# A change to a kernel

A Trainium2 kernel in Tile. Each change is traced through the code before it is run; then its result is given, and at the end why.

## The inputs

The reference program's inputs, by name, type and shape:

~~~text
x: float32 [8, 128, 512]
itok_B_2_6: int32 [8]
itok_B_3_7: int32 [8]
itok_Bx16_0_63: int32 [8, 16]
itok_B_207_1644: int32 [8]
itok_B_0_7: int32 [8]
L0_cond_W_gate: float32 [1376, 512]
L0_cond_W_up: float32 [1376, 512]
L0_cond_W_down: float32 [512, 1376]
L0_cond_A_gate: float32 [1, 16, 16, 512]
L0_cond_B_gate: float32 [1, 16, 1376, 16]
L0_cond_A_up: float32 [1, 16, 16, 512]
L0_cond_B_up: float32 [1, 16, 1376, 16]
L0_cond_A_down: float32 [1, 16, 16, 1376]
L0_cond_B_down: float32 [1, 16, 512, 16]
L0_ffn_base_W: float32 [512, 512]
L0_ffn_router_W: float32 [8, 512]
L0_ffn_lora_A: float32 [8, 512, 16]
L0_ffn_lora_B: float32 [8, 16, 512]
L1_cond_A: float32 [8, 512, 16]
L1_cond_B: float32 [8, 16, 512]
L1_ffn_A: float32 [8, 16, 512]
L1_ffn_B: float32 [8, 512, 16]
L1_ffn_Wr: float32 [8, 512]
L1_ffn_br: float32 [8]
L2_cond_Wq: float32 [4096, 512]
L2_cond_Wk: float32 [1024, 512]
L2_cond_Wv: float32 [1024, 512]
L2_cond_Wo: float32 [512, 4096]
L2_cond_q_norm_w: float32 [128]
L2_cond_k_norm_w: float32 [128]
L2_cond_k_cache: float32 [64, 32, 8, 128]
L2_cond_v_cache: float32 [64, 32, 8, 128]
L2_ffn_W: float32 [512, 512]
L2_ffn_b: float32 [512]
L2_ffn_A: float32 [512, 32]
L2_ffn_Bmat: float32 [32, 512]
L2_ffn_LiMEs: float32 [8, 32]
L3_cond_W: float32 [512, 512]
L3_cond_Wr: float32 [8, 512]
L3_cond_A: float32 [8, 16, 512]
L3_cond_B: float32 [8, 512, 16]
L3_ffn_A_w: float32 [512, 512]
L3_ffn_B_w: float32 [512, 512]
L3_ffn_Wq_w: float32 [16, 512]
L3_ffn_keys: float32 [64, 16]
~~~

## The kernel

This version passes the check below. Parts that the changes do not touch are left out, as marked.

~~~python
import itertools
import math
from contextlib import ExitStack
from types import SimpleNamespace
import concourse.bass as bass
import concourse.tile as tile
from concourse import bass_isa, mybir
from concourse._compat import with_exitstack
F32 = mybir.dt.float32
I32 = mybir.dt.int32
AF = mybir.ActivationFunctionType
ALU = mybir.AluOpType
AX = mybir.AxisListType
PSUM = bass.MemoryType.PSUM
P = 128
NB = 8
NT = NB * P
D = 512
DC = D // P
TG = NT // 512
FF = 1376
NF = (FF + P - 1) // P
HQ, HK, HD = 32, 8, 128
L = 512
LK = L + P
NQ = 8
GK = HK // NQ
REP = HQ // HK
# ... lines 29 to 33 left out
TWO_PI = 2.0 * math.pi
# ... lines 35 to 40 left out
def forward(ctx: ExitStack, tc: tile.TileContext, a: dict, out: bass.AP):
    nc = tc.nc
    pe, act, dve, pool, sp = nc.tensor, nc.scalar, nc.vector, nc.gpsimd, nc.sync
    def mm(o, lhsT, rhs, start, stop):
        pe.matmul(o, lhsT, rhs, start=start, stop=stop)
    const = ctx.enter_context(tc.tile_pool(name="const", bufs=1))
    xpool = ctx.enter_context(tc.tile_pool(name="xpool", bufs=1))
    ypool = ctx.enter_context(tc.tile_pool(name="ypool", bufs=1))
    c1 = ExitStack()
    ew = c1.enter_context(tc.tile_pool(name="ew", bufs=2, side="right"))
    ex = {"sm": c1.enter_context(tc.tile_pool(name="sm", bufs=2, side="right"))}
# ... lines 52 to 57 stand in the diff
    st = cg.enter_context(tc.tile_pool(name="st", bufs=2))
    def gate_weights(f, by=sp, parts=(slice(0, DC),)):
        fw = min(P, FF - f * P)
        fs = slice(f * P, f * P + fw)
        ws = [st.tile([P, DC, P], F32, tag="w" + n, name=f"w{n}_{f}") for n in "gu"]
        for cs in parts:
            for n, w in zip("gu", ws):
                by.dma_start(w[:, cs, :fw], a[f"W{n}T"].rearrange("(c p) o -> p c o", p=P)[:, cs, fs])
        return ws
    ids0_i = const.tile([P, NB], I32, tag="lora_ids_i", name="lora_ids_i")
    for c in range(DC):
        for t in (slice(0, 256), slice(256, 512)) if c == 0 else (slice(0, 512),):
            sp.dma_start(x[:, c, t], a["xT"][c * P : (c + 1) * P, t])
        if c == 0:
            first = gate_weights(0, act, (slice(0, 1), slice(1, 2), slice(2, DC)))
        if c == 1:
            sp.dma_start(ids0_i, a["lora_ids"].partition_broadcast(P))
    sp.dma_start(x[:, :, 512:NT], a["xT"].rearrange("(c p) t -> p c t", p=P)[:, :, 512:NT])
# ... lines 76 to 78 left out
    nought = w0.tile([P, NT // 4], F32, tag="tdm", name="nought")
    dve.memset(nought, 0.0)
    ramp = w0.tile([P, P], F32, tag="ramp", name="ramp")
# ... lines 82 to 89 left out
    within32 = w0.tile([P, 32], F32, tag="within32", name="within32")
# ... lines 91 to 103 left out
    ident = const.tile([P, P], F32, tag="ident", name="ident")
    block16 = const.tile([P, 8], F32, tag="block16", name="block16")
    dve.tensor_scalar(block16, eight, p_div16, None, ALU.is_equal)
    def ints(name, n, where=const):
# ... lines 108 to 113 left out
    def rows(name, n, where=const):
# ... lines 115 to 143 left out
    bias3 = const.tile([P, NB, 8], F32, tag="bias3", name="bias3")
# ... lines 145 to 171 left out
    def load_small(dst_pool, name, shape, src, tag=None, bufs=None):
# ... lines 173 to 176 left out
    def chunks(ap):
        return ap.rearrange("(c p) o -> p c o", p=P)
    HB = NB // TG
    def experts(tag, wmr, topk, mult, bias, wB, base, yT, evac, mid_of=None, width=136):
# ... lines 181 to 186 left out
        def mids(g, bank):
            m = sm.tile([P, HB, width], F32, tag="mid", name=f"mid_{tag}_{g}")
            for j in range(HB // 2):
                ps = bank([P, 2, width], f"midp_{tag}_{g}_{j}")
                for i in range(2):
                    t0 = (g * HB + 2 * j + i) * P
# ... lines 193 to 236 left out
        def mix(g, bank):
            pt = bank([P, HB, P], f"midTp_{tag}_{g}")
# ... lines 239 to 267 left out
    with c0:
        psp = c0.enter_context(tc.tile_pool(name="psp", bufs=8, space=PSUM))
# ... lines 270 to 276 left out
        idle = psp.tile([P, NT // 4], F32, tag="mm", name="idle")
        for _ in range(5):
            mm(idle, nought[:, 0:P], nought, True, True)
        Ag, Au = gathered("Ag", D), gathered("Au", D)
        Bg, Bu = gathered("Bg", FF), gathered("Bu", FF)
        Ad, Bd = gathered("Ad", FF), gathered("Bd", D)
# ... lines 283 to 287 left out
                ps = psp.tile([P, 4, P], F32, tag="mm", name=f"{name}_{q}")
# ... lines 289 to 297 left out
        def quarter(j):
            return slice(j * NT // 4, (j + 1) * NT // 4)
        def slot(j):
            return slice(j * 32, (j + 1) * 32)
        def mmq(o, lhsT, rhs, start, stop):
            pe.matmul(o, lhsT, rhs, start=start, stop=stop, skip_group_check=True)
        def bank(name):
            return psp.tile([P, 2, NT // 4], F32, tag="mm", name=name)
# ... lines 306 to 358 left out
        def gates_by_seven(f, A, meanwhile):
# ... lines 360 to 365 left out
            def new(name, g):
                return st.tile([P, NT // 4], F32, tag=f"{name}{g}", name=f"{name}_{f}_{g}", bufs=1)[:fw]
            B = []
            for g in range(TG):
                b11, _, b21, b22 = token_blocks(g)
                t1, t2, t3, t4 = (xs[:, g, k] for k in range(4))
                one, two, six = (bank(f"{n}_{f}_{g}")[:fw] for n in ("g1", "g2", "g6"))
# ... lines 373 to 413 left out
        NH = NF // 2
        wd = []
        def down_loaded():
            for k in range(2):
# ... lines 418 to 425 left out
                wd.append(t)
# ... lines 427 to 438 left out
        def h_sums(g, t, held=lambda: None):
            (b11, b12), (b21, b22) = (
                [h[:, NH * i : NH * (i + 1), quarter(2 * g + j)] for j in range(2)] for i in range(2)
# ... lines 442 to 445 left out
            held((b11, b21, b22, t1, t2, b12, t4))
            kept(dve.tensor_tensor(b12, b22, b12, ALU.subtract))
        kept = tc.keep_in_program_order
        with tc.issue_after(rows_known.ins):
            for g in range(TG):
                token_sums(g)
            A = weight_sums(1, second, dve)
        banks = gates(0, first, lora_in)
        lora_gates(0, banks)
        rot, angles, turn_angles = rotary(tc, rp, w0, lens, part, rows, kept)
        tabled = tables()
        for f in range(1, NF):
# ... lines 458 to 460 left out
            if f == 2:
                down_loaded()
            if f == NF // 2:
                AW = [down_weights(0, wop.tile([P, 3, NH, P], F32, tag="os", name="wds_0"))]
        cg.close()
# ... lines 466 to 471 stand in the diff
                mm(ps, wb1T[:, c, :], wmr1[:, c, :], c == 0, c == DC - 1)
            act.copy(w11, ps)
        tdm = w0.tile([P, NT // 4], F32, tag="tdm", name="tdm")
        def lora_down(AdT):
            ps = bank("td")
            for f in range(NF):
                fw = min(P, FF - f * P)
                for j in range(4):
                    mmq(ps[slot(j), 0, :], AdT[:fw, f, slot(j)], h[:fw, f, quarter(j)], f == 0, f == NF - 1)
            pair_masked(tdm, ps[:, 0, :])
        class Down:
            def __init__(self, g, k):
                self.g, self.k = g, k
                self.even, self.odd = (bank(f"dn_{g}_{k}_{j}") for j in range(2))
                self.p1, self.u = (
                    st.tile([P, NT // 4], F32, tag=n, name=f"{n}_dn_{g}_{k}") for n in ("dp", "du")
# ... lines 488 to 490 left out
            def into(self, o, l, r, start=False):
                for f in range(NH):
                    mmq(o, l[:, f, :], r[:, f, :], start and f == 0, False)
            def begin(self):
                a11, b11 = AW[self.k][0], HB_[self.g][0]
                self.into(self.even[:, 0], a11, b11, True)
                kept(act.copy(self.p1, self.even[:, 0]))
            def go_on(self):
# ... lines 499 to 511 left out
                for (i, j), ps in self.c.items():
                    mmq(ps, wd[self.k][:last, 2 * NH, i * P : (i + 1) * P],
                        h[:last, 2 * NH, quarter(2 * self.g + j)], False, False)
            def lora(self):
                for (i, j), ps in self.c.items():
                    o, q = 2 * self.k + i, 2 * self.g + j
                    mmq(ps, Bd[slot(q), o * P : (o + 1) * P], tdm[slot(q), :], False, True)
            def out(self):
                for (i, j), ps in self.c.items():
                    y = y0[:, 2 * self.k + i, quarter(2 * self.g + j)]
                    if (i, j) == (0, 0):
                        act.copy(y, ps)
# ... lines 524 to 526 left out
            return psp.tile(shape, F32, tag="mm", name=name)
        HB_ = []
        downs = [Down(0, k) for k in range(2)]
        def meanwhile(blocks):
            HB_.append(blocks)
            wT = transposed(wb1, D, "wb1T", tag="AgT")
            downs[0].begin()
            ranks_to_ranks(wT)
            AW.append(down_weights(1, st.tile([P, 3, NH, P], F32, tag="wds", name="wds_1", bufs=1)))
            AT = transposed(Ad, FF, "AdT", tag="Bg")
            downs[1].begin()
            lora_down(AT)
        h_sums(0, ypool.tile([P, 3, NH, NT // 4], F32, tag="y", name="hs_0"), meanwhile)
# ... lines 540 to 545 stand in the diff
        for d in downs:
            d.out()
        turn_angles()
        downs = [Down(1, k) for k in range(2)]
        downs[0].begin()
        downs[0].go_on()
        mids0, route0, mix0, outs0 = experts("l0", wmr0, "probs", 2.0, None, wB0, base0, y0, add_to_x)[:4]
# ... lines 553 to 560 left out
    ww = ctx.enter_context(tc.tile_pool(name="ww", bufs=1))
    psa = ExitStack()
    with psa:
        c2 = psa.enter_context(ExitStack())
        ps_ = psa.enter_context(tc.tile_pool(name="psa", bufs=2, space=PSUM, reuse_waits="tile"))
        sums = nc.dram_tensor("sums", (HQ * NB // REP, REP * P), F32, kind="Internal").ap()
        def small_bank(shape, name):
            return ps_.tile(shape, F32, tag="av", name=name)
        def large_bank(shape, name):
            return ps_.tile(shape, F32, tag="st", name=name, bufs=3)
        att = attention(tc, a, x, ident, lens, kvrow, part, ww, wop, ypool, sums, rot, eps, ps_, c2, chunks, mm)
        l1 = att.scratch([P, DC * P + NT], "l1")
        wa1 = l1[:, 0 : DC * P].rearrange("p (c r) -> p c r", c=DC)
        sp.dma_start(wa1, chunks(a["wa1"]))
        t1 = l1[:, DC * P : DC * P + NT]
        def adapt(g):
            tok = slice(g * 512, (g + 1) * 512)
# ... lines 578 to 581 left out
        mids1, route1, mix1, outs1 = experts(
            "l1", None, None, 16.0, br.unsqueeze(1).to_broadcast([P, NB, 8]), wB1, None, None, add_to_x,
# ... lines 584 to 597 left out
        att.begun(adapted)
# ... lines 599 to 603 left out
        att.first(lambda: mix1(1, small_bank), lambda *o: outs1(1, o, large_bank))
        kept = nc.dram_tensor("kept_x", (P, DC, NT), F32, kind="Internal").ap()
        c1.close()
        cl = ExitStack()
        late = cl.enter_context(tc.tile_pool(name="late", bufs=1, side="right"))
        def bank(tag, shape, name):
            return ps_.tile(shape, F32, tag=tag, name=name, bufs=2 if tag == "av" else 3)
        def room(tag, shape, name):
            return (ypool if tag == "y" else wop).tile(shape, F32, tag=tag, name=name)
        def end_of(in_order):
# ... lines 614 to 620 stand in the diff
        c3 = ExitStack()
        w3 = c3.enter_context(tc.tile_pool(name="w3", bufs=1, reuse_waits="tile"))
        ex["sm"] = c3.enter_context(tc.tile_pool(name="sm3", bufs=2, side="right", reuse_waits="tile"))
        end.open3(w3, ex["sm"])
        end.layer2(y2, bank, do=range(NB - 2, NB))
    redo_i = const.tile([P, 1], I32, tag="redo_i", name="redo_i")
    def sums_checked():
        odd, all_ = (w3.tile([P, HQ * NB], F32, tag=t, name=t) for t in ("odd", "all"))
        sp.dma_start(all_, sums.rearrange("n (a c) -> (n a) c", c=HQ * NB))
# ... lines 630 to 637 left out
    with c3:
        psp = c3.enter_context(tc.tile_pool(name="ps3", bufs=8, space=PSUM, reuse_waits="tile"))
        end.layer3(lambda tag, shape, name: psp.tile(shape, F32, tag="mm", name=name), sums_checked)
    cl.close()
    redo = nc.values_load(redo_i[0:1, 0:1], min_val=0, max_val=1)
    with tc.If(redo > 0):
        sp.dma_start(x, kept)
        y2 = attention_any(tc, a, x, ident, lens, kvrow, part, ww, wop, ypool, eps, rows, chunks, mm)
        with ExitStack() as c3:
            late = c3.enter_context(tc.tile_pool(name="late_a", bufs=1, side="right"))
            w3 = c3.enter_context(tc.tile_pool(name="w3_a", bufs=1))
            ex["sm"] = c3.enter_context(tc.tile_pool(name="sm3_a", bufs=2, side="right"))
            psp = c3.enter_context(tc.tile_pool(name="ps3_a", bufs=8, space=PSUM))
            def bank(tag, shape, name):
                return psp.tile(shape, F32, tag="mm", name=name)
# ... lines 653 to 659 stand in the diff
            end.load_w2()
            end.load_aw()
            end.shifted()
            end.open3(w3, ex["sm"])
            end.layer2(y2, bank)
            end.layer3(bank)
def attention(tc, a, x, ident, lens, kvrow, part, ww, wop, ypool, sums, rot, eps, psa, c2, chunks, mm):
    nc = tc.nc
    pe, act, dve, pool, sp = nc.tensor, nc.scalar, nc.vector, nc.gpsimd, nc.sync
    NC = LK // P
    NP = NB // 2
# ... lines 671 to 675 left out
    hide = ap.tile([P, NB, 4], F32, tag="hide", name="hide")
    dve.tensor_tensor(
        hide,
        kpos.unsqueeze(1).to_broadcast([P, NB, 4]),
        lens.unsqueeze(2).to_broadcast([P, NB, 4]),
# ... lines 681 to 684 left out
    for m in ("k", "q"):
        ws = ap.tile([P, NB, HD], F32, tag="ts" + m, name="ts" + m)
        wx = ap.tile([P, NB, HD], F32, tag="tx" + m, name="tx" + m)
        for dst, w, tr in ((ws, straight[m], "cos"), (wx, crossed[m], "sin")):
            for i in range(2):
                h = slice(i * 64, (i + 1) * 64)
                pool.tensor_tensor(
                    dst[:, :, h], w[:, h].unsqueeze(1).to_broadcast([P, NB, 64]), trig[tr], ALU.mult
# ... lines 693 to 697 left out
    for k in range(4):
        vals.append(ap.tile([P, NC, HD], F32, tag=f"vals{k}", name=f"vals{k}"))
    kvp = c2.enter_context(tc.tile_pool(name="kvp", bufs=2))
    wk = c2.enter_context(tc.tile_pool(name="wk", bufs=2))
    kc = a["k_cache"].rearrange("g s (q h) d -> (g s q) (h d)", q=NQ)
    vc = a["v_cache"].rearrange("g s (q h) d -> (g s q) (h d)", q=NQ)
    steps = [(qd, p) for qd in range(NQ) for p in range(NP)]
    S = {n: {} for n in range(len(steps))}
    turned, turned_new = (
        nc.dram_tensor("turned_" + name, (len(steps), 4, 32, 4, m, 32), F32, kind="Internal").ap()
        for name, m in (("cached", 8), ("new", 2 * REP + 2))
    )
    W, WO = {}, {}
    running = []
    def kept(i):
        return tc.keep_in_program_order(i) if running or i.ins.engine == pool.engine else i
# ... lines 714 to 728 left out
    def weights(qd):
        W[qd] = w = blocks(ww, "q", f"q7_{qd}", KW)
        at = 0
# ... lines 732 to 741 left out
        for _ in ops:
# ... lines 743 to 770 left out
    def tokens(n, tag="xs"):
# ... lines 772 to 777 left out
        if 0 < qd < NQ - 1:
            if not kept_sums:
                late.append(late[0].tile([P, NP, 4, 2, P], F32, tag="yT", name="xs_all"))
# ... lines 781 to 799 left out
        one = psa.tile([P, n], F32, tag="mm", name=f"{name}_one", bufs=3)
        p6, p5, fresh = two()
        six = psa.tile([P, n], F32, tag="mm", name=f"{name}_six", bufs=3)
# ... lines 803 to 827 left out
    def project(n, at={}):
# ... lines 829 to 840 left out
        def copied(ps):
            for to, here in places(0, 0):
                kept(act.copy(to, ps[:, here]))
        S[n].update(q=q, k=k, ssq=wk.tile([P, 2, REP + 1], F32, tag="ssq", name=f"ssq_{n}"))
        def two():
            p6 = psa.tile([P, KW], F32, tag="st", name=f"q_six_{n}", bufs=3)
            return p6, psa.tile([P, KW], F32, tag="mm", name=f"q_five_{n}", bufs=3), True
# ... lines 848 to 860 left out
        for v, here, to in (
            (s["q"][:, 1], slice(0, REP), s["ssq"][:, 1, 0:REP]), (s["k"][:, :, 0], slice(REP, REP + 2), s["ssq"][:, :, REP])
        ):
# ... lines 864 to 915 left out
    def written(dst, t, by=(sp,)):
        for q in range(4):
            kept(by[q % len(by)].dma_start(dst[:, :, q].rearrange("b i m d -> i b m d"), t[32 * q : 32 * q + 32]))
    def turn(n, by=(sp,)):
# ... lines 920 to 941 left out
    def fetch(n):
        s = S[n]
        m = 2 * REP
        src = turned_new[n].rearrange("b i a m d -> (b i) a m d")
# ... lines 946 to 948 left out
    def weigh(n, j, then={}):
        s = S[n]
        b = 2 * steps[n][1] + j
        s["pT", j] = pT = wk.tile([P, NC, REP, P], F32, tag="pT", name=f"pT_{n}_{j}")
        for c in range(NC):
            ps = psa.tile([P, REP * P], F32, tag="st", name=f"st_{n}_{j}_{c}", bufs=3)
# ... lines 955 to 967 left out
    def added(n, j):
        t, u = (wk.tile([P, REP * P], F32, tag=f"part{k}{j * (k == 0)}", name=f"part{k}_{n}_{j}", bufs=1) for k in range(2))
        c = [S[n]["pT", j][:, k, :, :].rearrange("p i t -> p (i t)") for k in range(NC)]
        S[n]["part", j] = t
        for o, l, r in ((t, c[0], c[1]), (u, c[2], c[3]), (t, t, u), (t, t, c[4])):
            kept(dve.tensor_tensor(o, l, r, ALU.add))
            yield
# ... lines 975 to 994 left out
    def mix(n, j):
        v, pT = vals[n % 2 * 2 + j], S[n]["pT", j]
        S[n]["av", j] = ps = psa.tile([P, REP * P], F32, tag="av", name=f"av_{n}_{j}")
# ... lines 998 to 1007 left out
            kept(dve.tensor_tensor(oT, S[n]["av", j], R, ALU.mult))
# ... lines 1009 to 1015 left out
    def leave(n, at={}):
        qd, p = steps[n]
        A = S[n]["oA"]
        y2 = Y[0]
# ... lines 1020 to 1030 left out
        def two():
            t = psa.tile([P, 2, HW], F32, tag="mm", name=f"wo_two_{n}", bufs=3)
# ... lines 1033 to 1037 left out
    Y = []
    def scratch(shape, name):
        return wk.tile(shape, F32, tag="pT", name=name)
# ... lines 1041 to 1047 left out
    def begun(behind):
# ... lines 1049 to 1051 left out
    def first(mixed, outs_):
# ... lines 1053 to 1063 left out
        def rest():
# ... lines 1065 to 1067 left out
            y2 = ypool.tile([P, NB, D], F32, tag="y", name="y2")
# ... lines 1069 to 1077 left out
    def run(pool_, end_of, bank, keep):
        late.append(pool_)
        y2 = Y[0]
# ... lines 1081 to 1088 left out
        end, prepared = None, iter(())
# ... lines 1090 to 1092 left out
        for n, (qd, p) in enumerate(steps):
# ... lines 1094 to 1107 left out
            if after:
# ... lines 1109 to 1119 left out
                leave(n - 1, {
# ... lines 1121 to 1123 left out
                    "c22": lambda: (every(wo_ops), keys_terms(), rotated(after), normed(after), turn(after)),
# ... lines 1125 to 1130 left out
            sums_of = added(n, 1)
            next(sums_of)
            summed(n, 0)
            if n == 0:
                next(sums_of)
# ... lines 1136 to 1140 left out
            if 0 < n < len(steps) - 2 and steps[n + 2][1] == 0:
                w_ops = W[steps[n + 2][0]].factors()
            inverted(n, some(w_ops))
            if n + 2 == len(steps):
                end.load_w2()
                end.load_aw()
            if left:
                end.shifted()
            if n == 0:
                every(tokens(2))
            if n == 5:
                prepared = end.prepare(bank, lambda shape, name: wk.tile(shape, F32, tag="xs", name=name, bufs=1))
            next(prepared, None)
            every(mix(n, 1))
            next(prepared, None)
# ... lines 1156 to 1158 left out
            if 0 < n < len(steps) - 2:
                turn_cached(n + 2)()
                some(w_ops)()
                every(tokens(n + 2))
            if n == 3:
                kept(keep())
            if n == 4:
                end = end_of(kept)
# ... lines 1167 to 1178 stand in the diff
def rotary(tc, rp, tp, lens, part, rows, kept):
    nc = tc.nc
    act, dve, pool = nc.scalar, nc.vector, nc.gpsimd
    freq = rows("inv_freq", 64, tp)
    norms = {n: rows(n + "_norm", HD, tp) for n in "qk"}
    shape = [P, NB, 64]
    pos = rp.tile([P, NB], F32, tag="pos", name="pos")
# ... lines 1186 to 1191 left out
    def steps():
        yield dve.tensor_scalar(pos, lens, part, None, ALU.add)
        yield dve.tensor_tensor(
            ang, pos.unsqueeze(2).to_broadcast(shape), freq.unsqueeze(1).to_broadcast(shape), ALU.mult
        )
        for name, turn in (("sin", 0.0), ("cos", 0.25)):
            k = tp.tile(shape, F32, tag="Au", name="k_" + name)
            r = red[name]
            yield dve.tensor_scalar(k, ang, 1.0 / TWO_PI, turn, ALU.mult, ALU.add)
            yield dve.tensor_scalar(k, k, ROUND, None, ALU.add)
            yield dve.tensor_scalar(k, k, ROUND, None, ALU.subtract)
            yield dve.scalar_tensor_tensor(r, k, -PI_A, ang, ALU.mult, ALU.add)
            yield dve.scalar_tensor_tensor(r, k, -PI_B, r, ALU.mult, ALU.add)
            yield dve.scalar_tensor_tensor(r, k, -PI_C, r, ALU.mult, ALU.add)
            if turn:
                yield dve.tensor_scalar(r, r, turn * TWO_PI, None, ALU.add)
            yield dve.tensor_scalar(r, r, PI_MAX, -PI_MAX, ALU.min, ALU.max)
        for n, scale in (("q", 1.0 / math.sqrt(HD)), ("k", 1.0)):
            w, wx = norms[n], crossed[n]
            yield dve.tensor_scalar(straight[n], w, scale, None, ALU.mult)
            yield dve.tensor_scalar(wx[:, 0:64], w[:, 64:128], -scale, None, ALU.mult)
            yield dve.tensor_scalar(wx[:, 64:128], w[:, 0:64], scale, None, ALU.mult)
# ... lines 1214 to 1216 left out
    return (trig, straight, crossed), steps(), last
def attention_any(tc, a, x, ident, lens, kvrow, part, ww, wop, ypool, eps, rows, chunks, mm):
    nc = tc.nc
    pe, act, dve, pool, sp = nc.tensor, nc.scalar, nc.vector, nc.gpsimd, nc.sync
    y2 = ypool.tile([P, NB, D], F32, tag="y", name="y2a")
    with ExitStack() as c2:
        rp = c2.enter_context(tc.tile_pool(name="rp", bufs=1))
        psa = c2.enter_context(tc.tile_pool(name="psa", bufs=2, space=PSUM))
        with tc.tile_pool(name="ra", bufs=1) as tp:
# ... lines 1226 to 1230 left out
        with tc.tile_pool(name="kpos_i", bufs=1) as tp:
# ... lines 1232 to 1236 left out
        wk = c2.enter_context(tc.tile_pool(name="wk", bufs=2))
# ... lines 1238 to 1255 left out
        W = {}
        def weights(qd):
            wkv = ww.tile([P, DC, 2 * GK * HD], F32, tag="qs", name=f"wkv_{qd}")
# ... lines 1259 to 1286 left out
        def project(qd, b):
# ... lines 1288 to 1311 left out
            ps = psa.tile([P, 512], F32, tag="mm", name=f"kv_{id_}")
# ... lines 1313 to 1317 left out
            qs = []
            for g in range(GK):
                ps = psa.tile([P, 512], F32, tag="mm", name=f"q_{id_}_{g}")
# ... lines 1321 to 1339 left out
            qs = [rope(t, "q", REP, tabs["q"], f"q_{id_}_{g}") for g, t in enumerate(qs)]
            return dict(id=id_, qs=qs, k=k2, kn=kn, vn=vn, kv=kv, mask=mask, nrs=nrs)
        def turn(s):
            id_ = s["id"]
            kT = wk.tile([P, GK, LK], F32, tag="kT", name=f"kT_{id_}")
            ps = psa.tile([P, GK, P], F32, tag="mm", name=f"kTn_{id_}")
# ... lines 1346 to 1350 left out
                ps = psa.tile([P, 512], F32, tag="mm", name=f"kTc_{id_}_{g}")
# ... lines 1352 to 1354 left out
                ps = psa.tile([P, 512], F32, tag="mm", name=f"qTp_{id_}_{g}")
# ... lines 1356 to 1367 left out
        def softmax(s, g, i, sc, pT, id_):
# ... lines 1369 to 1380 left out
            src = sc.rearrange("p (c t) -> p c t", t=P)
# ... lines 1382 to 1385 left out
        def mix(s, qd, b, g, pT, id_):
            ps = psa.tile([P, 512], F32, tag="mm", name=f"av_{id_}")
            nk = GK * HD
            for c in range(LK // P):
                v = s["vn"][:, c, g * HD : (g + 1) * HD] if c < 4 else s["kv"][:, nk + g * HD : nk + (g + 1) * HD]
                mm(ps, v, pT[:, c, :, :].rearrange("p i t -> p (i t)"), c == 0, c == LK // P - 1)
            oT = wk.tile([P, REP * P], F32, tag="oT", name=f"oT_{id_}", bufs=1)
            act.copy(oT, ps)
            ps = psa.tile([P, 512], F32, tag="mm", name=f"wo_{id_}")
            for i in range(REP):
                mm(ps, oT[:, i * P : (i + 1) * P], WO[qd][g][:, i, :], i == 0, i == REP - 1)
            if qd == 0 and g == 0:
                dve.tensor_copy(y2[:, b, :], ps)
            else:
                dve.tensor_tensor(y2[:, b, :], ps, y2[:, b, :], ALU.add)
        LAG = 2
        queue = []
        def drain(n):
            while len(queue) > n:
                s, qd, b, g, i, sc, pT = queue.pop(0)
                id_ = f"{qd}_{b}_{g}_{i}"
                softmax(s, g, i, sc, pT, id_)
                if i == REP - 1:
                    mix(s, qd, b, g, pT, id_)
        steps = [(qd, b) for qd in range(NQ) for b in range(NB)]
        WO = {}
        def prepare(n):
            qd, b = steps[n]
# ... lines 1414 to 1416 left out
        s = prepare(0)
        turn(s)
        for n, (qd, b) in enumerate(steps):
            more = n + 1 < len(steps)
            for g in range(GK):
                pT = wk.tile([P, LK // P, REP, P], F32, tag="pT", name=f"pT_{qd}_{b}_{g}", bufs=1)
                for i in range(REP):
                    sc = scores(s, g, i, f"{qd}_{b}_{g}_{i}")
                    queue.append((s, qd, b, g, i, sc, pT))
                    drain(LAG)
                    at = g * REP + i
                    if b == 0 and at == LAG:
                        WO[qd] = out_weights(qd)
                    if more and at == LAG:
                        later = prepare(n + 1)
                    if more and at == GQ - 2:
                        turn(later)
            if more:
                s = later
# ... lines 1436 to 1442 stand in the diff
    NE, NR = 64, 8
    NA = NT // 2 // P
    HB = NB // TG
    WR = 136 + NE
    def half(g):
        return slice(g * 512, (g + 1) * 512)
    def slot(j):
        return slice(j * 32, (j + 1) * 32)
    def mmq(o, lhsT, rhs, start, stop):
        return pe.matmul(o, lhsT, rhs, start=start, stop=stop, skip_group_check=True)
    def small(name, shape, src):
        t = early.tile(shape, F32, tag=name, name=name)
        kept(sp.dma_start(t, src))
        return t
    L3 = SimpleNamespace()
    Y2T = []
    A2 = small("A2", [P, DC, 32], chunks(a["A2"]))
# ... lines 1460 to 1478 stand in the diff
            kept(pe.matmul(ps[:, c, :], A2T[:, c * P : (c + 1) * P], LiT, start=True, stop=True))
        kept(act.copy(WH[:, :, 8:16], ps))
    W = {}
    def load_w2():
        W["2"] = tile_of_w2([P, DC, D], "WT2")
        kept(sp.dma_start(W["2"], chunks(a["W2T"])))
    def load_aw():
        W["a"] = tile_of_aw([P, DC, D], "AwT")
        kept(sp.dma_start(W["a"], chunks(a["AwT"])))
    def turn(y2, b, bank):
        if not Y2T:
            Y2T.append(early.tile([P, DC, NT], F32, tag="yT", name="y2T"))
        ps = bank("mm", [P, DC, P], f"y2T_{b}")
# ... lines 1492 to 1526 stand in the diff
        n8 = [P, NA, 8]
        def new(name, shape=n8):
            return sm.tile(shape, F32, tag="r_" + name, name=name + "2")
        big = new("big", [P, 2])
        for k in range(2):
            dve.tensor_reduce(
                big[:, k : k + 1], hd[:, :, 8 * k : 8 * k + 8], AX.XY, ALU.max, apply_absolute_value=True
# ... lines 1534 to 1539 left out
        dve.tensor_scalar(lg, hd[:, :, 0:8], top[:, 0:1], None, ALU.mult)
        dve.scalar_tensor_tensor(lg, hd[:, :, 8:16], top[:, 1:2], lg, ALU.mult, ALU.add)
        def over8(t):
            return t.unsqueeze(2).to_broadcast(n8)
        mx = new("mx", [P, NA])
# ... lines 1545 to 1548 left out
        s = new("s", [P, NA])
# ... lines 1550 to 1552 left out
        first = new("first")
        for i in range(NA):
            dve.max(first[:, i, :], p[:, i, :])
        m = new("m")
        dve.tensor_tensor(m, p, first[:, :, 1:2].to_broadcast(n8), ALU.subtract)
# ... lines 1558 to 1561 left out
        s2 = new("s2", [P, NA])
# ... lines 1563 to 1565 left out
        dve.tensor_tensor(p, p, over8(s2), ALU.mult)
        Z["p"] = p
    def gains(bank):
        p = Z["p"]
        pt = bank("mm", [P, NA, P], "pT2")
        for i in range(NA):
# ... lines 1572 to 1601 stand in the diff
            sp.dma_start(t, src)
            return t
        L3.w3 = w3
# ... lines 1605 to 1611 stand in the diff
            pool.memset(t, 0.0)
# ... lines 1613 to 1619 stand in the diff
        L3.steps = experts("l3", L3.wmr, "logits", 2.0, bias3, None, None, x, None, width=WR)
        L3.zgT = w3.tile([P, DC, NT], F32, tag="zgT", name="zgT")
    def copied(shape, name, ps, dst=None):
# ... lines 1623 to 1640 stand in the diff
            mmq(ps[slot(o), :], L3.wq[:, o, :], L3.W[:, o, :], True, True)
        qw = copied([P, D], "qw3", ps)
        ps = bank("mm", [P, P], "qbp")
        for o in range(DC):
            mmq(ps[slot(o), :], L3.wq[:, o, :], L3.wBT[:, o, :], True, True)
        qb = copied([P, P], "qb3", ps)
        yield
        ps = bank("mm", [P, DC, NE], "fkp")
        for d in range(DC):
            mm(ps[:, d, :], qw[:, d * P : (d + 1) * P], L3.keys, True, True)
        copied(None, None, ps, L3.wmr[:, :, 136:WR])
        ps = bank("mm", [P, NE], "gkp")
        mm(ps, qb, L3.keys, True, True)
        L3.GK = copied([P, NE], "gk3", ps)
# ... lines 1655 to 1671 left out
    class Seven:
        def __init__(self, name, bank, A, B):
            self.A, self.B = A, B
            self.even, self.odd = (bank("mm", [P, 2, 256], f"{name}_{i}") for i in range(2))
            self.p1, self.u = (
                L3.w3.tile([P, 256], F32, tag=f"seven_{n}", name=f"{n}_{name}", bufs=2) for n in ("p", "u")
# ... lines 1678 to 1680 left out
        def into(self, o, l, r, start=False):
            for c in range(2):
                mmq(o, l[:, c, :], r[:, c, :], start and c == 0, False)
# ... lines 1684 to 1699 left out
    S = {}
# ... lines 1701 to 1707 left out
        L3.F = L3.w3.tile([P, DC, D], F32, tag="F3", name="F3")
# ... lines 1709 to 1721 left out
        ps = bank("mm", [P, D], "gp")
        for o in range(DC):
            mm(ps, L3.wBT[:, o, :], W["a"][:, o, :], o == 0, o == DC - 1)
        L3.G = copied([P, D], "g3", ps)
    gates = {}
    def scores(g, bank):
        M, T = L3.steps[4:]
        w3 = L3.w3
        n64 = [P, HB, NE]
        ps = bank("mm", n64, f"sc3_{g}")
        for i in range(HB):
            mm(ps[:, i, :], T[g][:, i * P : (i + 1) * P], L3.GK, True, True)
        def new(name, shape=n64):
            return w3.tile(shape, F32, tag=name, name=f"{name}_{g}", bufs=2)
# ... lines 1736 to 1759 left out
    def ranks(g, bank):
        T = L3.steps[5]
        NG = NE // 2
        for k in range(HB // 2):
# ... lines 1764 to 1766 left out
            for i in range(2):
                b = 2 * k + i
                zg = L3.w3.tile([P, 512], F32, tag="zg", name=f"zg_{g}_{b}", bufs=4)
                for j in range(2):
                    ps, more = f.c[i, j]
                    part = slice(j * 256, (j + 1) * 256)
                    mmq(ps, T[g][:, b * P : (b + 1) * P], L3.G[:, part], False, True)
# ... lines 1774 to 1776 left out
                    dve.tensor_tensor(
                        zg[:, part].rearrange("p (e r) -> p e r", r=NR),
                        ps.rearrange("p (e r) -> p e r", r=NR),
                        gates[g][:, b, j * NG : (j + 1) * NG].unsqueeze(2).to_broadcast([P, NG, NR]),
                        ALU.mult,
                    )
                G3[g * HB + b] = zg
    def turned(g, bank):
        for i in range(HB):
            b = g * HB + i
            ps = bank("mm", [P, DC, P], f"zT3_{b}")
            for c in range(DC):
                pe.transpose(ps[:, c, :], G3[b][:, c * P : (c + 1) * P], ident)
            act.copy(L3.zgT[:, :, b * P : (b + 1) * P], ps)
# ... lines 1791 to 1795 left out
    def last(g, k):
        f = S["o", g, k]
        f.go_on()
        for (i, j), (ps, more) in reversed(f.c.items()):
            o = 2 * k + i
            tok = slice(g * 512 + j * 256, g * 512 + (j + 1) * 256)
            t = x[:, o, tok]
            if more is not None:
                dve.tensor_tensor(t, t, more, ALU.add)
        for ij in ((1, 1), (0, 1), (0, 0), (1, 0)):
            ps = f.c[ij][0]
            o = 2 * k + ij[0]
            tok = slice(g * 512 + ij[1] * 256, g * 512 + (ij[1] + 1) * 256)
# ... lines 1809 to 1841 stand in the diff
            return bank("mm", shape, name)
        weights_summed()
        mids(0, plain)
        route(0)
        fold_ranks(bank)
# ... lines 1847 to 1857 left out
        last_sums(0, tile_of_w2)
# ... lines 1859 to 1866 left out
        for k in range(2):
            last_begun(1, k, bank)
        last_sums(1, tile_of_aw)
        for k in range(2):
            S["o", 1, k].B = S["z", 1]
# ... lines 1872 to 1878 stand in the diff
    import numpy as np
    i = {k: np.asarray(v) for k, v in i.items()}
    h = {}
    h["xT"] = i["x"].reshape(NT, D).T
    for name, key in (
# ... lines 1884 to 1890 left out
    h["Ad"] = i["L0_cond_A_down"].reshape(256, FF)
    h["Bg"] = i["L0_cond_B_gate"][0].transpose(0, 2, 1).reshape(256, FF)
# ... lines 1893 to 1909 left out
    h["A2"], h["Bmat"] = i["L2_ffn_A"], i["L2_ffn_Bmat"]
    h["Li"], h["LiT"] = i["L2_ffn_LiMEs"], i["L2_ffn_LiMEs"].T
# ... lines 1912 to 1914 left out
    h["wB3"] = i["L3_cond_B"].transpose(0, 2, 1).reshape(128, D)
    h["base3"] = i["L3_cond_W"].T
# ... lines 1917 to 1933 left out
~~~

## The check

Each version is built for the chip and then run in the instruction-level simulator with its race detector on. The run must end, and the outputs must be finite and agree with the reference within bounds. A version can fail by a data race, a semaphore race, a deadlock, NaN or inf, wrong values, a read of memory that it has not written, or a refusal by the build. The simulator fills memory that was never written with NaN and refuses most reads of bytes that still belong to an earlier tile. Tile gives a tile its slot at its first write; tiles of one tag take their slots in the order in which the code first writes them, while other ready work may be reordered; a deadlock over slots is found when the kernel is built.

## Change 1, to the kernel above

~~~diff
--- before.py
+++ after.py
@@ -52,6 +52,19 @@
     wop = ctx.enter_context(tc.tile_pool(name="wop", bufs=1))
     rp = c1.enter_context(tc.tile_pool(name="rp", bufs=1, side="right"))
     x = xpool.tile([P, DC, NT], F32, tag="x", name="x")
+    w3T, wB3T, A2T = (
+        nc.dram_tensor(n, shape, F32, kind="Internal").ap()
+        for n, shape in (("w3_turned", (D, D)), ("wB3_turned", (D, P)), ("A2_turned", (32, D)))
+    )
+    late_weights = [
+        (a["base3"][d * P : (d + 1) * P, :], w3T[:, d * P : (d + 1) * P].rearrange("(b i) (q j) -> q i b j", i=32, j=32))
+        for d in range(DC)
+    ]
+    late_weights.append((a["wB3"], wB3T.rearrange("(b i) (q j) -> q i b j", i=32, j=32)))
+    late_weights.append((
+        a["A2"].rearrange("(c p) r -> p c r", p=P), A2T.rearrange("i (c q j) -> q i c j", q=4, j=32)
+    ))
+    late_turned = w3T, wB3T, A2T
     c0 = ExitStack()
     w0 = c0.enter_context(tc.tile_pool(name="w0", bufs=1))
     cg = ExitStack()
@@ -466,6 +479,15 @@
         st = c0.enter_context(tc.tile_pool(name="st2", bufs=2, reuse_waits="tile"))
         wb1 = load_small(w0, "wb1", [P, D], a["wb1"], tag="Au")
         w11 = const.tile([P, 136], F32, tag="w11", name="w11")
+        def weights_turned():
+            for n, (src, dst) in enumerate(late_weights):
+                t = w0.tile([P, 2, D], F32, tag=("Ad", "Bg")[n % 2], name=f"late_{n}")
+                m = math.prod(src.shape[1:])
+                first = t[:, 0, :m] if len(src.shape) == 2 else t[:, 0, :m].rearrange("p (c j) -> p c j", j=src.shape[2])
+                kept(sp.dma_start(first, src))
+                kept(dve.transpose(t[:, 1, :m], t[:, 0, :m]))
+                for q in range(4):
+                    kept(sp.dma_start(dst[q], t[32 * q : 32 * q + 32, 1, :m].rearrange("i (b j) -> i b j", j=32)))
         def ranks_to_ranks(wb1T):
             ps = psp.tile([P, 136], F32, tag="mm", name="w11p")
             for c in range(DC):
@@ -540,6 +562,7 @@
         for d in downs:
             d.go_on()
         h_sums(1, st.tile([P, 3, NH, NT // 4], F32, tag="hs", name="hs_1", bufs=1), HB_.append)
+        weights_turned()
         y0 = ypool.tile([P, DC, NT], F32, tag="y", name="y0")
         for d in downs:
             d.lora()
@@ -614,7 +637,7 @@
             return ending(
                 tc, a, out, x, ident, bias3, experts, late,
                 lambda shape, name: ww.tile(shape, F32, tag="q7", name=name),
-                lambda shape, name: ww.tile(shape, F32, tag="qs", name=name), room, chunks, mm, in_order,
+                lambda shape, name: ww.tile(shape, F32, tag="qs", name=name), room, chunks, mm, late_turned, in_order,
             )
         y2, end = att.run(late, end_of, bank, lambda: sp.dma_start(kept, x))
         c2.close()
@@ -653,7 +676,7 @@
             end = ending(
                 tc, a, out, x, ident, bias3, experts, late,
                 lambda shape, name: ww.tile(shape, F32, tag="q7", name=name),
-                lambda shape, name: ww.tile(shape, F32, tag="qs", name=name), room, chunks, mm,
+                lambda shape, name: ww.tile(shape, F32, tag="qs", name=name), room, chunks, mm, late_turned,
             )
             for _ in end.prepare(bank, lambda shape, name: late.tile(shape, F32, tag="oT", name=name)):
                 pass
@@ -1167,12 +1190,9 @@
             if qd == NQ - 1 and p:
                 for j in range(2):
                     end.turn(y2, 2 * (p - 1) + j, bank)
-            if n + 2 == len(steps):
-                end.low(0, bank)
-                end.anchors(0, bank)
         divided(n)
         every(outputs(n))
-        end.product(0, "st", bank)
+        end.product(0, ("st", "st"), bank)
         leave(n)
         return y2, end
     return SimpleNamespace(begin=begin, begun=begun, first=first, run=run, scratch=scratch)
@@ -1436,7 +1456,7 @@
         drain(0)
     return y2
 def ending(
-    tc, a, out, x, ident, bias3, experts, early, tile_of_w2, tile_of_aw, room, chunks, mm, kept=lambda i: i
+    tc, a, out, x, ident, bias3, experts, early, tile_of_w2, tile_of_aw, room, chunks, mm, late_turned, kept=lambda i: i
 ):
     nc = tc.nc
     pe, act, dve, pool, sp = nc.tensor, nc.scalar, nc.vector, nc.gpsimd, nc.sync
@@ -1460,19 +1480,17 @@
     LiT = small("LiT", [32, 8], a["LiT"])
     Li = small("Li", [8, 32], a["Li"])
     bcol = small("bcol", [P, DC], a["b2c"])
-    WH = early.tile([P, DC, 16], F32, tag="WH", name="WH")
+    WH = early.tile([P, DC, 32], F32, tag="WH", name="WH")
+    kept(pool.memset(WH[:, :, 16:32], 0.0))
     kept(sp.dma_start(WH[:, :, 0:8], chunks(a["W2T"])[:, :, 0:8]))
     b16 = early.tile([P, 16], F32, tag="b16", name="b16")
     kept(pool.memset(b16, 0.0))
     kept(sp.dma_start(b16[:, 0:8], a["b8"].partition_broadcast(P)))
-    zq = early.tile([P, TG, P], F32, tag="zq", name="zq")
+    zq = early.tile([P, NT // 4], F32, tag="zq", name="zq")
     hd = early.tile([P, NA, 16], F32, tag="hd", name="hd")
     def prepare(bank, room):
-        pt = bank("mm", [P, D], "A2Tp")
-        for c in range(DC):
-            kept(pe.transpose(pt[:32, c * P : (c + 1) * P], A2[:, c, :], ident))
         A2T = room([32, D], "A2T")
-        kept(act.copy(A2T, pt[:32]))
+        kept(sp.dma_start(A2T, late_turned[2]))
         yield
         ps = bank("mm", [P, DC, 8], "alp")
         for c in range(DC):
@@ -1492,35 +1510,39 @@
         for c in range(DC):
             pe.transpose(ps[:, c, :], y2[:, b, c * P : (c + 1) * P], ident)
         (act.copy if b % 2 else dve.tensor_copy)(Y2T[0][:, :, b * P : (b + 1) * P], ps)
-    def low(g, bank):
-        ps = bank("mm", [P, P], f"z2_{g}")
+    def quarter(q):
+        return slice(q * NT // 4, (q + 1) * NT // 4)
+    def low(bank):
+        ps = bank("mm", [P, NT // 4], "z2")
         for c in range(DC):
-            for j in range(HB):
-                b = g * HB + j
-                mmq(ps[slot(j), :], A2[:, c, :], Y2T[0][:, c, b * P : (b + 1) * P], c == 0, c == DC - 1)
-        dve.tensor_copy(zq[:, g, :], ps)
-    def anchors(g, bank):
-        ps = bank("mm", [P, 2, 16], f"hd_{g}")
-        for i in range(2):
-            t0 = (2 * g + i) * 2 * P
-            for c in range(DC):
-                mm(ps[:, i, :], Y2T[0][:, c, t0 + 1 : t0 + 2 * P : 2], WH[:, c, :], c == 0, c == DC - 1)
-        dve.tensor_tensor(
-            hd[:, 2 * g : 2 * g + 2, :], ps, b16.unsqueeze(1).to_broadcast([P, 2, 16]), ALU.add
-        )
+            for q in range(4):
+                mmq(ps[slot(q), :], A2[:, c, :], Y2T[0][:, c, quarter(q)], c == 0, c == DC - 1)
+        act.copy(zq, ps)
+    def anchors(bank, meanwhile):
+        ps = bank("mm", [P, P], "hdT")
+        for c in range(DC):
+            for q in range(4):
+                mmq(ps[slot(q), :], WH[:, c, :], Y2T[0][:, c, q * NT // 4 + 1 : (q + 1) * NT // 4 : 2], c == 0, c == DC - 1)
+        hdT = L3.w3.tile([P, P], F32, tag="hdT", name="hdTs")
+        dve.tensor_copy(hdT, ps)
+        meanwhile()
+        ps = bank("mm", [P, NA, 32], "hd")
+        pe.transpose(ps.rearrange("p q e -> p (q e)"), hdT, ident)
+        dve.tensor_tensor(hd, ps[:, :, 0:16], b16.unsqueeze(1).to_broadcast([P, NA, 16]), ALU.add)
     H = {}
     def shifted():
         for c in range(DC):
             kept(act.activation(x[:, c, :], x[:, c, :], AF.Identity, bias=bcol[:, c : c + 1]))
-    def product(b, tag, bank):
-        ps = bank(tag, [P, DC, P], f"h_{b}")
-        for o in range(DC):
-            for c in range(DC):
-                mmq(
-                    ps[:, o, :], W["2"][:, c, o * P : (o + 1) * P], Y2T[0][:, c, b * P : (b + 1) * P],
-                    o == 0 and c == 0, False,
-                )
-        H[b] = ps
+    def product(q, tags, bank, at=range(2), begun=False):
+        for i, tag in zip(at, tags):
+            ps = H[q, i] if begun else bank(tag, [P, 2, NT // 4], f"h_{q}_{i}")
+            for o in range(2):
+                for c in range(DC):
+                    mmq(
+                        ps[:, o, :], W["2"][:, c, (2 * i + o) * P : (2 * i + o + 1) * P], Y2T[0][:, c, quarter(q)],
+                        not begun and o == 0 and c == 0, begun and c == DC - 1,
+                    )
+            H[q, i] = ps
     sm = early
     Z = {}
     def routing():
@@ -1572,30 +1594,32 @@
             pe.transpose(pt[:8, i, :], p[:, i, :], ident)
         pT = L3.w3.tile([8, NA * P], F32, tag="pT", name="pTs2")
         act.copy(pT, pt[:8].rearrange("p i t -> p (i t)"))
-        pm = bank("mm", [P, TG, 64], "pmix")
-        for g in range(TG):
-            for j in range(HB):
-                b = g * HB + j
-                mmq(pm[slot(j), g, :], Li, pT[:, b * 64 : (b + 1) * 64], g == 0, True)
-        zp = L3.w3.tile([P, TG, P], F32, tag="zp", name="zp")
+        pm = bank("mm", [P, P], "pmix")
+        for q in range(4):
+            mmq(pm[slot(q), :], Li, pT[:, q * P : (q + 1) * P], True, True)
+        zp = L3.w3.tile([P, NT // 4], F32, tag="zp", name="zp")
         dve.scalar_tensor_tensor(
-            zp.rearrange("p g (t two) -> p g t two", two=2),
-            zq.rearrange("p g (t two) -> p g t two", two=2),
+            zp.rearrange("p (t two) -> p t two", two=2),
+            zq.rearrange("p (t two) -> p t two", two=2),
             0.5,
-            pm.unsqueeze(3).to_broadcast([P, TG, 64, 2]),
+            pm.unsqueeze(2).to_broadcast([P, P, 2]),
             ALU.mult,
             ALU.mult,
         )
         Z["zp"] = zp
-    def delta(g):
+    def delta(tags, bank):
         zp, Bm = Z["zp"], L3.Bm
-        for o in range(DC):
-            for j in range(HB):
-                mmq(H[g * HB + j][:, o, :], Bm[slot(j), o * P : (o + 1) * P], zp[slot(j), g, :], False, True)
-        for j in range(HB):
-            b = g * HB + j
-            t = x[:, :, b * P : (b + 1) * P]
-            dve.tensor_tensor(t, H[b], t, ALU.add)
+        for i, tag in enumerate(tags):
+            H[3, i] = bank(tag, [P, 2, NT // 4], f"h_3_{i}")
+        for i in range(2):
+            for o in range(2):
+                for q in range(4):
+                    at = (2 * i + o) * P
+                    mmq(H[q, i][:, o, :], Bm[slot(q), at : at + P], zp[slot(q), :], q == 3 and o == 0, q < 3)
+    def added(q):
+        for i in range(2):
+            t = x[:, 2 * i : 2 * i + 2, quarter(q)]
+            dve.tensor_tensor(t, H[q, i], t, ALU.add)
     def open3(w3, ex_sm):
         def load(name, shape, src):
             t = w3.tile(shape, F32, tag=name, name=name)
@@ -1605,7 +1629,7 @@
         L3.Bm = w3.tile([P, D], F32, tag="Bm", name="Bm2")
         for j in range(4):
             sp.dma_start(L3.Bm[slot(j), :], a["Bmat"])
-        L3.base = load("base3", [P, DC, D], chunks(a["base3"]))
+        L3.W = load("W3", [P, DC, D], chunks(late_turned[0]))
         L3.wq = w3.tile([P, DC, 32], F32, tag="Wq3", name="Wq3")
         L3.keys = w3.tile([P, NE], F32, tag="keys4", name="keys4")
         for t in (L3.wq, L3.keys):
@@ -1613,7 +1637,7 @@
         sp.dma_start(L3.wq[:, :, 0:16], chunks(a["Wq3"]))
         for j in range(4):
             sp.dma_start(L3.keys[32 * j : 32 * j + 16, :], a["keysT"])
-        L3.wB = load("wB3", [P, D], a["wB3"])
+        L3.wBT = load("wB3T", [P, DC, P], chunks(late_turned[1]))
         L3.wmr = w3.tile([P, DC, WR], F32, tag="wmr3", name="wmr3")
         sp.dma_start(L3.wmr[:, :, 0:136], chunks(a["wmr3"]))
         L3.Bw = load("BwT", [P, DC, D], chunks(a["BwT"]))
@@ -1623,18 +1647,6 @@
         t = L3.w3.tile(shape, F32, tag=name, name=name) if dst is None else dst
         act.copy(t, ps)
         return t
-    def weights_turned(bank):
-        L3.W = L3.w3.tile([P, DC, D], F32, tag="W3", name="W3")
-        for o in range(DC):
-            ps = bank("mm", [P, DC, P], f"W3p_{o}")
-            for d in range(DC):
-                pe.transpose(ps[:, d, :], L3.base[:, d, o * P : (o + 1) * P], ident)
-            copied(None, None, ps.rearrange("p c d -> p (c d)"), L3.W[:, o, :])
-            yield
-        ps = bank("mm", [P, DC, P], "wB3p")
-        for o in range(DC):
-            pe.transpose(ps[:, o, :], L3.wB[:, o * P : (o + 1) * P], ident)
-        L3.wBT = copied([P, DC, P], "wB3T", ps)
     def fold_scores(bank):
         ps = bank("mm", [P, D], "qwp")
         for o in range(DC):
@@ -1809,33 +1821,27 @@
             t = x[:, o, tok]
             dve.tensor_tensor(t, ps, t, ALU.add)
             sp.dma_start(out[o * P : (o + 1) * P, tok], t)
-    def layer2(y2, bank, held=lambda: None, do=range(NB)):
+    def layer2(y2, bank, do=range(NB)):
         for b in do:
             turn(y2, b, bank)
-        for g in range(TG):
-            if g or len(do) > HB:
-                low(g, bank)
-                anchors(g, bank)
+        anchors(bank, lambda: low(bank))
         where = ["mm"]
-        def free(tag, shape, name):
-            return bank(where[0], shape, name)
-        turning, folding = weights_turned(free), fold_scores(free)
-        for b in range(HB):
-            if b not in H:
-                product(b, "av" if b == HB - 1 else "st", bank)
-                next(turning, None)
+        folding = fold_scores(lambda tag, shape, name: bank(where[0], shape, name))
+        if (0, 0) not in H:
+            product(0, ("st", "st"), bank)
+        product(1, ("st", "av"), bank)
         routing()
+        product(2, ("av",), bank)
+        next(folding)
         gains(bank)
-        product(HB, "av", bank)
-        next(turning, None)
-        delta(0)
+        product(2, ("mm",), bank, range(1, 2))
+        delta(("mm", "mm"), bank)
+        for q in range(3):
+            added(q)
+        product(3, ("mm", "mm"), bank, begun=True)
+        added(3)
         where[0] = "st"
-        for b in range(HB + 1, NB):
-            product(b, "mm", bank)
-            for _ in turning:
-                pass
-            next(folding, None)
-        delta(1)
+        next(folding, None)
     def layer3(bank, between=lambda: None):
         mids, route, mix = L3.steps[:3]
         def plain(shape, name):
@@ -1872,7 +1878,7 @@
         last(1, 0)
         last(1, 1)
     return SimpleNamespace(
-        prepare=prepare, load_w2=load_w2, load_aw=load_aw, turn=turn, low=low, anchors=anchors,
+        prepare=prepare, load_w2=load_w2, load_aw=load_aw, turn=turn,
         product=product, shifted=shifted, open3=open3, layer2=layer2, layer3=layer3,
     )
 def arrays_of(i):
~~~

### Trace

1. Hunks in order.
- Forward head: three Internal DRAM tensors `w3_turned` (512,512), `wB3_turned` (512,128), `A2_turned` (32,512), and six (source, destination view) pairs.
- `weights_turned`: tiles `late_n` [P,2,D] in `w0`, tags "Ad"/"Bg" by turns; SP loads, DVE transpose, four SP stores each; called after `h_sums(1, ...)`.
- Both `ending(...)` calls and the signature gain `late_turned`.
- `run`: `low`/`anchors` at n=30 removed; `product(0, ("st", "st"), bank)`.
- `ending`: `WH` 32 wide with a memset, `zq` [P,256], A2T by DMA, `low` and `anchors` by quarter, `product` by (quarter, half).
- `gains`, `delta`, `added`: quarter layout.
- `open3`: `L3.W` and `L3.wBT` loaded, `base`/`wB` and the PE `weights_turned` gone.
- `layer2` reordered; `low`/`anchors` leave the namespace.

2. Index check of the DRAM transposes. The DVE transpose works in 32x32 blocks: the Trainium skill's VectorE page says a 128x128 operand becomes a grid of independently transposed blocks. So out[32q+i, 32b+j] = in[32q+j, 32b+i]. For d=0, in = base3[32q+j, 32b+i]; the store puts it at `w3T[32b+i, 32q+j]`, which is base3 transposed. d=3 adds 384 to the column. The load `chunks(late_turned[0])` gives W[p,c,o] = base3[o, cP+p]; the removed code gave W[p,o,dP+t] = base3[dP+t, oP+p]. Equal. wB3: wBT[p,c,r] = wB3[r, cP+p], as before.

3. A2: source shape (128,4,32), m = 4*32 = 128, three dims, so the `"p (c j) -> p c j"` branch with j=32. Out[32q+i, 32c+j] = A2[cP+32q+j, i]. The view `"i (c q j) -> q i c j"` puts it at A2T[i, 128c+32q+j]. Correct. The store source `t[32q:32q+32, 1, :m]` viewed `i (b j)` has b=4, matching c=4; for m=512, b=16 matches. SBUF partitions stay in dim 0.

4. Does `kept` in `weights_turned` name the function or the DRAM tensor `kept_x`? The call stands in the `c0` part, after `kept = tc.keep_in_program_order` and before `kept = nc.dram_tensor("kept_x", ...)`. It is the function. `first` inside is a new local, so the outer gate weights are untouched.

5. Slots "Ad" and "Bg". late_0 (Ad) needs the gathered Ad dead: its reader `transposed(Ad, FF, "AdT", tag="Bg")` is earlier. late_1 (Bg) needs AdT dead: `lora_down(AT)` runs in `meanwhile`, earlier. late_2 waits for late_0's four stores, ahead of it on SP. late_5 (A2) follows late_3. Every wait points backward in program order, so the kept SP and DVE chains form no cycle. `d.lora()` reads Bd and tdm, other tags. AdT takes 11*128*4 = 5632 bytes against 4096 for a late tile; `gathered` is left out, and if Ad has FF columns it takes 5504. The slots then do not grow.

6. Are the turned arrays written before being read? The Trainium skill's DMA page gives no order between two DMAs on one queue; a semaphore wait is needed. Tile records accesses and makes the waits, and `A2T`, `w3T`, `wB3T` are accessed through the same DRAM tensors on both sides. All writes are traced in `c0`; the reads are in `prepare` (n=5) and `open3`, also in the If branch. Closed by the dependency tracking.

7. `prepare` now fills A2T by an SP DMA into tag "xs". The earlier xs tiles belong to steps before qd=1 (`if 0 < qd < NQ - 1` goes to `xs_all`), whose products precede n=5. The wait is backward. The first `yield` remains, so the count of `next(prepared)` calls still reaches the WH copy.

8. `WH`: columns 0:8 by DMA, 8:16 by `act.copy`, 16:32 by `pool.memset`, SBUF, legal for GpSimd. All 32 are written before `anchors`. Growth is 4*16*4 = 256 bytes in `late`, while `w3` drops base3 (8192) and wB3 (2048) and gains hdT (512).

9. `anchors`: q=0 reads tokens 1,3,...,255 (128 columns), q=3 reads 769..1023. Output `ps[slot(q), :]`, M=32, full K. Four starts in one bank: the Trainium skill's PSUM page says a start clears bits only in the quadrants written, so the interleaved c loop keeps each quadrant's sum. The transpose turns row 32q+e into `ps[t, q, e]`; `hd[:, q, :]` is token 256q+1+2t, as the old 2g+i indexing. Rows 16..31 of each slot are zero, so no NaN enters. `L3.w3` exists because `open3` precedes `layer2` in both paths.

10. `low`: z for quarter q in partitions 32q.., 256 columns, 1 KiB of a bank. `pm` takes `pT[:, q*P:(q+1)*P]`, anchor set i=q, one start per quadrant. The broadcast [P,P,2] matches zq viewed (128,2). The DVE op has one tensor in PSUM. Shapes agree.

11. `product` flags. q=0, i=0: start at o=0,c=0 clears the bank; o=1,c=0 has start false and finds clear bits, so it overwrites. `delta` adds with stop true. q=3: delta starts at o=0, o=1 overwrites on clear bits, then `product(3, ..., begun=True)` never starts and stops at c=3. W2 columns (2i+o)*P match `at`. Each bank is [P,2,256] = 2 KiB.

12. Row tiles in `delta`: K=32 at partition 32q, consecutive q write `H[q, i]`, a different bank per q, so different row tiles never share a bank. Could row tile 3's writes to H[3,i] collide with product(3)? Both are TensorE writes, with full K afterwards. The PSUM page reports collisions between different row tiles of one tiling mode, and product(3) uses the whole array. The order q<3 (full, then row tile) and q=3 (row tile, then full) both rest on in-order matmuls.

13. Bank count, main path: st 3, av 2, mm 3. `product(0)` takes st,st; blocks 0,1 were turned at n=29 (p=1), covering quarter 0. `leave(n)` then visibly wants mm: one, six, `wo_two` = 3. Its lines 1020 to 1030 are left out; one st remains. Then product(1): st, av; product(2): av. Folding, pT2 and pmix use mm and are released by their readers. H[2,1], H[3,0], H[3,1] fill mm: eight held. Nothing else asks for a bank until `added` 0..2 release theirs; product(3) reuses held banks. `fkp` and `gkp` use st, freed by `added(0)` and `added(1)`. No slot cycle.

14. If path: one tag with 8 slots. Held before gains: H00, H01, H10, H11, H20 = 5; qwp, qbp, pT2, pmix come and go; then three more make 8. This needs a freed slot to be taken out of order, which Tile's free pool allows. `(0, 0) not in H` is true there, since `ending` makes a new H.

15. Folding: the printed part has one `yield` after qb, then fkp and GK. Two `next` calls finish it. Lines 1655 to 1671 are left out; GK, the result that `scores` needs, is already set in the printed lines.

16. Are removed names still used? `held` and `low`/`anchors` of the namespace have no printed caller. `L3.base` and `L3.wB` have no printed reader; parts of the folds are left out. `layer2` is called with `do=` or nothing.

17. `added(q)`: x[:, 2i:2i+2, quarter(q)] against [P,2,256], in place, one PSUM input; all four quarters and both halves are covered once.

18. Weighing: transposes, quarter indexing, start flags and bank counts all close. The riskiest new access is H[3,i], opened by `delta` and finished by `product(..., begun=True)`; it closes on `q == 3 and o == 0` together with `not begun and ...`. What remains is the unprinted lines of `leave`, `gathered` and the folds. The forecast is a pass.

Verdict before the run: it passes the check (chance of passing: 86 in 100).

### Result

The version passed the check.

## Why change 1 passed

A near version read memory that it had not written, or went out of bounds:

~~~text
RuntimeError: Attempt to read data for psum tensor pmix_10293 (id: 747) accessed memory that's potentially conflicting with
  - qwp_10272 (line 633, id: 744)
~~~

From that version to this one:

~~~diff
--- before.py
+++ after.py
@@ -1597,5 +1597,5 @@
         pm = bank("mm", [P, P], "pmix")
         for q in range(4):
-            mmq(pm[slot(q), :], Li, pT[:, q * P : (q + 1) * P], q == 0, True)
+            mmq(pm[slot(q), :], Li, pT[:, q * P : (q + 1) * P], True, True)
         zp = L3.w3.tile([P, NT // 4], F32, tag="zp", name="zp")
         dve.scalar_tensor_tensor(
~~~

The fragile place is `pm` in `gains`. Its four matmuls each write 32 rows, so each touches one quadrant of the bank. The Trainium skill's PSUM page states the deciding rule: a start clears the written-bits only in the quadrants that its matmul writes, and a matmul without one adds wherever the bit is still set.

The near version's `q == 0` cleared quadrant 0 only. `next(folding)` runs before `gains(bank)`, and `qwp` writes all four slots with start, 512 columns wide, leaving bits set. In `qwp`'s former bank, the matmuls for q = 1, 2, 3 would add to its old data. The message names exactly this pair: reading `pmix` conflicts with `qwp`. That the read is the accumulating one is likely, since only the start flag differs. `True, True` starts every quadrant. The old kernel was protected by `g == 0`, true for each of its four slots on the first group.

On a chip the page's rule gives silently wrong sums for the near version (not run).

In `delta`, `q == 3 and o == 0` suffices because that matmul writes all 128 partitions and clears the whole bank. The o = 1 half then overwrites, and `product(3, ..., begun=True)` adds.

The trace in hindsight. The forecast was right. Step 10 decided it with "one start per quadrant" for `pm`, using the rule stated in step 9; it did not name `qwp`'s leftover bits as the danger. Step 11 closes the other flags.

Step 13's "freed by added(0) and added(1)" holds for the three st banks together, but `added(0)` alone frees two of them, `H[0, 0]` and `H[0, 1]`, enough for `fkp` and `gkp`. Its eight held banks recount correctly.

Steps 5, 7, 13, 15 and 16 rested partly on left-out lines (`gathered`, `tokens`, `leave`, the end of the folds). The pass settles for the checker that no slot cycle or missing name hides there. It does not settle step 12's row-tile question on a chip.

To carry over. When a change re-lays matmuls that write 32-partition slots of one PSUM bank, check that the first matmul into each quadrant carries its own start, because a start in one slot leaves an earlier tile's written-bits set in the others.
